# Quadrant packing of the narrow matmuls (router logits, low-rank gate, RMS statistics and their broadcast, attention scores), norm weight folded into Wo, and expert inputs moved to the attention pool

A Trainium2 kernel in Tile, reviewed for correctness before it was run.

## The reference

~~~python
import numpy as np
import jax
import jax.numpy as jnp
def _softmax(x, axis=-1):
    return jax.nn.softmax(x, axis=axis)
def _gelu(x):
    return jax.nn.gelu(x, approximate=True)
def _silu(x):
    return jax.nn.silu(x)
def _sigmoid(x):
    return jax.nn.sigmoid(x)
def _layernorm(x, axis=-1, eps=1e-05):
    m = jnp.mean(x, axis=axis, keepdims=True)
    v = jnp.var(x, axis=axis, keepdims=True)
    return (x - m) / jnp.sqrt(v + eps)
def _scatter_add(tgt, idx, src, axis=0):
    return tgt.at[idx].add(src)
def _segment_sum(src, seg, n):
    return jax.ops.segment_sum(src, seg, n)
kernel_name = 'mk_recurrent_d1_jaxref_r4_78e0d2'
def setup_inputs(seed: int=0):
    np.random.seed(seed)
    _w = jnp.asarray
    def _L0_attn_setup():
        import jax, jax.numpy as jnp
        import numpy as np
        EMBED = 512
        HEADS = 16
        HEAD_DIM = EMBED // HEADS
        CHUNK = 128
        BASE = 10000.0
        EPS = 1e-06
        def _alibi_log_decay(h):
            slopes = 2.0 ** (-8.0 * (jnp.arange(h, dtype=jnp.float32) + 1.0) / h)
            return -slopes
        def _lrpe_rotate(x):
            b, n, h, d = x.shape
            half = d // 2
            theta = BASE ** (-2.0 * jnp.arange(half, dtype=jnp.float32) / d)
            ang = jnp.arange(n, dtype=jnp.float32)[:, None] * theta[None, :]
            cos = jnp.cos(ang)[None, :, None, :]
            sin = jnp.sin(ang)[None, :, None, :]
            x1, x2 = (x[..., :half], x[..., half:])
            return jnp.concatenate([x1 * cos - x2 * sin, x1 * sin + x2 * cos], axis=-1)
        def _lightning_attn(q, k, v, log_lam):
            b, n, h, d = q.shape
            C = CHUNK
            nc = n // C
            qc = q.reshape(b, nc, C, h, d).transpose(1, 0, 2, 3, 4)
            kc = k.reshape(b, nc, C, h, d).transpose(1, 0, 2, 3, 4)
            vc = v.reshape(b, nc, C, h, d).transpose(1, 0, 2, 3, 4)
            i = jnp.arange(C, dtype=jnp.float32)
            diff = i[:, None] - i[None, :]
            D = jnp.where(diff[None] >= 0, jnp.exp(log_lam[:, None, None] * diff[None]), 0.0)
            decay_q = jnp.exp(log_lam[None, :] * (i[:, None] + 1.0))
            decay_k = jnp.exp(log_lam[None, :] * (C - 1.0 - i[:, None]))
            lam_C = jnp.exp(log_lam * C)
            def step(S, qkv):
                qi, ki, vi = qkv
                scores = jnp.einsum('bthd,bshd->bhts', qi, ki) * D[None]
                o_intra = jnp.einsum('bhts,bshd->bthd', scores, vi)
                o_inter = jnp.einsum('bthd,bhde->bthe', qi * decay_q[None, :, :, None], S)
                S_new = lam_C[None, :, None, None] * S + jnp.einsum('bshd,bshe->bhde', ki * decay_k[None, :, :, None], vi)
                return (S_new, o_intra + o_inter)
            S0 = jnp.zeros((b, h, d, d), q.dtype)
            _, o = jax.lax.scan(step, S0, (qc, kc, vc))
            return o.transpose(1, 0, 2, 3, 4).reshape(b, n, h, d)
        def _gated_group_rmsnorm(o, gate, weight):
            b, n, d = o.shape
            x = o * jax.nn.sigmoid(gate)
            xg = x.reshape(b, n, HEADS, HEAD_DIM)
            ms = jnp.mean(xg * xg, axis=-1, keepdims=True)
            xg = xg * jax.lax.rsqrt(ms + EPS)
            return xg.reshape(b, n, d) * weight
        key = jax.random.key(seed)
        ks = jax.random.split(key, 8)
        b, n, d = (2, 512, EMBED)
        std = 0.02
        return {'x': jax.random.normal(ks[0], (b, n, d), jnp.float32), 'Wq': jax.random.normal(ks[1], (d, d), jnp.float32) * std, 'Wk': jax.random.normal(ks[2], (d, d), jnp.float32) * std, 'Wv': jax.random.normal(ks[3], (d, d), jnp.float32) * std, 'Wo': jax.random.normal(ks[4], (d, d), jnp.float32) * std, 'Wg1': jax.random.normal(ks[5], (d, HEAD_DIM), jnp.float32) * std, 'Wg2': jax.random.normal(ks[6], (HEAD_DIM, d), jnp.float32) * std, 'norm_weight': jnp.ones((d,), jnp.float32)}
    _L0_attn_in = _L0_attn_setup()
    def _L0_ffn_setup():
        import jax, jax.numpy as jnp
        import numpy as np
        B, S, D = (1, 512, 512)
        F = 128
        E = 16
        K = 4
        def _swiglu(x, wg, wu, wd):
            return jax.nn.silu(x @ wg) * (x @ wu) @ wd
        key = jax.random.key(seed)
        ks = jax.random.split(key, 10)
        s = 0.02
        return {'hidden_states': jax.random.normal(ks[0], (B, S, D), dtype=jnp.float32), 'gate_w': jax.random.normal(ks[1], (E, D), dtype=jnp.float32) * s, 'Wg': jax.random.normal(ks[2], (E, D, F), dtype=jnp.float32) * s, 'Wu': jax.random.normal(ks[3], (E, D, F), dtype=jnp.float32) * s, 'Wd': jax.random.normal(ks[4], (E, F, D), dtype=jnp.float32) * s, 'sWg': jax.random.normal(ks[5], (D, F), dtype=jnp.float32) * s, 'sWu': jax.random.normal(ks[6], (D, F), dtype=jnp.float32) * s, 'sWd': jax.random.normal(ks[7], (F, D), dtype=jnp.float32) * s, 'shared_gate_w': jax.random.normal(ks[8], (D, 1), dtype=jnp.float32) * s}
    _L0_ffn_in = _L0_ffn_setup()
    _d = {'L0_attn_x': _L0_attn_in['x'], 'L0_attn_Wq': _L0_attn_in['Wq'], 'L0_attn_Wk': _L0_attn_in['Wk'], 'L0_attn_Wv': _L0_attn_in['Wv'], 'L0_attn_Wo': _L0_attn_in['Wo'], 'L0_attn_Wg1': _L0_attn_in['Wg1'], 'L0_attn_Wg2': _L0_attn_in['Wg2'], 'L0_attn_norm_weight': _L0_attn_in['norm_weight'], 'L0_ffn_gate_w': _L0_ffn_in['gate_w'], 'L0_ffn_Wg': _L0_ffn_in['Wg'], 'L0_ffn_Wu': _L0_ffn_in['Wu'], 'L0_ffn_Wd': _L0_ffn_in['Wd'], 'L0_ffn_sWg': _L0_ffn_in['sWg'], 'L0_ffn_sWu': _L0_ffn_in['sWu'], 'L0_ffn_sWd': _L0_ffn_in['sWd'], 'L0_ffn_shared_gate_w': _L0_ffn_in['shared_gate_w']}
    _x0 = _d['L0_attn_x']
    _d['L0_attn_x'] = jax.random.normal(jax.random.fold_in(jax.random.key(seed), 1), (8, 512, 512), dtype=_x0.dtype)
    del _x0
    return _d
def reference(L0_attn_x, L0_attn_Wq, L0_attn_Wk, L0_attn_Wv, L0_attn_Wo, L0_attn_Wg1, L0_attn_Wg2, L0_attn_norm_weight, L0_ffn_gate_w, L0_ffn_Wg, L0_ffn_Wu, L0_ffn_Wd, L0_ffn_sWg, L0_ffn_sWu, L0_ffn_sWd, L0_ffn_shared_gate_w):
    def _L0_attn_ref(x, Wq, Wk, Wv, Wo, Wg1, Wg2, norm_weight):
        import jax, jax.numpy as jnp
        import numpy as np
        EMBED = 512
        HEADS = 16
        HEAD_DIM = EMBED // HEADS
        CHUNK = 128
        BASE = 10000.0
        EPS = 1e-06
        def _alibi_log_decay(h):
            slopes = 2.0 ** (-8.0 * (jnp.arange(h, dtype=jnp.float32) + 1.0) / h)
            return -slopes
        def _lrpe_rotate(x):
            b, n, h, d = x.shape
            half = d // 2
            theta = BASE ** (-2.0 * jnp.arange(half, dtype=jnp.float32) / d)
            ang = jnp.arange(n, dtype=jnp.float32)[:, None] * theta[None, :]
            cos = jnp.cos(ang)[None, :, None, :]
            sin = jnp.sin(ang)[None, :, None, :]
            x1, x2 = (x[..., :half], x[..., half:])
            return jnp.concatenate([x1 * cos - x2 * sin, x1 * sin + x2 * cos], axis=-1)
        def _lightning_attn(q, k, v, log_lam):
            b, n, h, d = q.shape
            C = CHUNK
            nc = n // C
            qc = q.reshape(b, nc, C, h, d).transpose(1, 0, 2, 3, 4)
            kc = k.reshape(b, nc, C, h, d).transpose(1, 0, 2, 3, 4)
            vc = v.reshape(b, nc, C, h, d).transpose(1, 0, 2, 3, 4)
            i = jnp.arange(C, dtype=jnp.float32)
            diff = i[:, None] - i[None, :]
            D = jnp.where(diff[None] >= 0, jnp.exp(log_lam[:, None, None] * diff[None]), 0.0)
            decay_q = jnp.exp(log_lam[None, :] * (i[:, None] + 1.0))
            decay_k = jnp.exp(log_lam[None, :] * (C - 1.0 - i[:, None]))
            lam_C = jnp.exp(log_lam * C)
            def step(S, qkv):
                qi, ki, vi = qkv
                scores = jnp.einsum('bthd,bshd->bhts', qi, ki) * D[None]
                o_intra = jnp.einsum('bhts,bshd->bthd', scores, vi)
                o_inter = jnp.einsum('bthd,bhde->bthe', qi * decay_q[None, :, :, None], S)
                S_new = lam_C[None, :, None, None] * S + jnp.einsum('bshd,bshe->bhde', ki * decay_k[None, :, :, None], vi)
                return (S_new, o_intra + o_inter)
            S0 = jnp.zeros((b, h, d, d), q.dtype)
            _, o = jax.lax.scan(step, S0, (qc, kc, vc))
            return o.transpose(1, 0, 2, 3, 4).reshape(b, n, h, d)
        def _gated_group_rmsnorm(o, gate, weight):
            b, n, d = o.shape
            x = o * jax.nn.sigmoid(gate)
            xg = x.reshape(b, n, HEADS, HEAD_DIM)
            ms = jnp.mean(xg * xg, axis=-1, keepdims=True)
            xg = xg * jax.lax.rsqrt(ms + EPS)
            return xg.reshape(b, n, d) * weight
        b, n, d = x.shape
        q = (x @ Wq).reshape(b, n, HEADS, HEAD_DIM)
        k = (x @ Wk).reshape(b, n, HEADS, HEAD_DIM)
        v = (x @ Wv).reshape(b, n, HEADS, HEAD_DIM)
        q = jax.nn.silu(q)
        k = jax.nn.silu(k)
        q = _lrpe_rotate(q)
        k = _lrpe_rotate(k)
        log_lam = _alibi_log_decay(HEADS)
        o = _lightning_attn(q, k, v, log_lam).reshape(b, n, d)
        gate = x @ Wg1 @ Wg2
        o = _gated_group_rmsnorm(o, gate, norm_weight)
        return o @ Wo
    def _L0_ffn_ref(hidden_states, gate_w, Wg, Wu, Wd, sWg, sWu, sWd, shared_gate_w):
        import jax, jax.numpy as jnp
        import numpy as np
        B, S, D = (1, 512, 512)
        F = 128
        E = 16
        K = 4
        def _swiglu(x, wg, wu, wd):
            return jax.nn.silu(x @ wg) * (x @ wu) @ wd
        bsz, seq_len, dim = hidden_states.shape
        flat = hidden_states.reshape(-1, dim)
        T = flat.shape[0]
        router_logits = flat @ gate_w.T
        router_probs = jax.nn.softmax(router_logits.astype(jnp.float32), axis=-1)
        routing_weights, selected_experts = jax.lax.top_k(router_probs, K)
        routing_weights = routing_weights / routing_weights.sum(axis=-1, keepdims=True)
        routing_weights = routing_weights.astype(hidden_states.dtype)
        comb = jnp.sum(jax.nn.one_hot(selected_experts, E, dtype=flat.dtype) * routing_weights[..., None], axis=1)
        mixed = jnp.zeros_like(flat)
        for e in range(E):
            out_e = _swiglu(flat, Wg[e], Wu[e], Wd[e])
            mixed = mixed + comb[:, e:e + 1] * out_e
        shared = _swiglu(flat, sWg, sWu, sWd)
        shared_gate = jax.nn.sigmoid(flat @ shared_gate_w)
        return (mixed + shared * shared_gate).reshape(bsz, seq_len, dim)
    x = L0_attn_x
    xn = _layernorm(x, axis=-1)
    s = _L0_attn_ref(xn, L0_attn_Wq, L0_attn_Wk, L0_attn_Wv, L0_attn_Wo, L0_attn_Wg1, L0_attn_Wg2, L0_attn_norm_weight)
    g = _silu(_L0_ffn_ref(xn, L0_ffn_gate_w, L0_ffn_Wg, L0_ffn_Wu, L0_ffn_Wd, L0_ffn_sWg, L0_ffn_sWu, L0_ffn_sWd, L0_ffn_shared_gate_w))
    x = x + s * g
    return x
_drawn_inputs = setup_inputs
def setup_inputs(seed=0):
    import zlib
    import numpy as np
    out = dict(_drawn_inputs(seed))
    spreads = {'L0_attn_norm_weight': (1.0, 0.6)}
    factors = {'L0_attn_Wq': 8.0,
     'L0_attn_Wk': 8.0,
     'L0_attn_Wv': 8.0,
     'L0_attn_Wo': 8.0,
     'L0_attn_Wg1': 8.0,
     'L0_attn_Wg2': 8.0,
     'L0_ffn_gate_w': 8.0,
     'L0_ffn_Wg': 8.0,
     'L0_ffn_Wu': 8.0,
     'L0_ffn_Wd': 8.0,
     'L0_ffn_sWg': 8.0,
     'L0_ffn_sWu': 8.0,
     'L0_ffn_sWd': 8.0,
     'L0_ffn_shared_gate_w': 8.0}
    for name, (base, spread) in spreads.items():
        noise = np.random.default_rng([zlib.crc32(name.encode()), seed]).standard_normal(out[name].shape)
        drawn = base * np.exp(spread * noise) if base else spread * noise
        out[name] = jnp.asarray(drawn.astype(out[name].dtype))
    for name, factor in factors.items():
        out[name] = (out[name] * factor).astype(out[name].dtype)
    return out
~~~

## The kernel before

This version passed the check below.

~~~python
from contextlib import ExitStack, nullcontext
import numpy as np
import concourse.bass as bass
import concourse.tile as tile
from concourse import mybir
from concourse._compat import with_exitstack
from concourse.ap import dram_disjoint_views
F32 = mybir.dt.float32
I32 = mybir.dt.int32
U32 = mybir.dt.uint32
AF = mybir.ActivationFunctionType
ALU = mybir.AluOpType
AX = mybir.AxisListType
P = 128
B, N, D = 8, 512, 512
H, HD = 16, 32
G, HG = 4, 4
C = 128
NC = N // C
NT = B * NC
KC = D // P
E, F, TOPK = 16, 128, 4
EA = E + 1
RK = HD
LN_EPS, RMS_EPS = 1e-5, 1e-6
BASE = 10000.0
NB = (B * N * TOPK + E * (P - 1)) // P
WE = KC * 2 * F + D
FIRST = 4
SWAP = [(i + HD // 2) % HD for i in range(HD)]
def shape_constants():
    f = np.float32
    c = {}
    lam = -(f(2.0) ** (f(-8.0) * (np.arange(H, dtype=f) + f(1.0)) / f(H))).astype(f)
    i = np.arange(C, dtype=f)
    diff = i[None, :] - i[:, None]
    dec = np.exp(lam[None, :, None] * np.maximum(diff, f(0.0))[:, None, :])
    c["dmask"] = np.where(diff[:, None, :] >= 0, dec, f(0.0))
    dq = np.exp(lam[:, None] * (i[None, :] + f(1.0)))
    c["dq"] = np.repeat(dq.reshape(G, HG, 1, C), HD, axis=2).reshape(G, P, C).transpose(1, 0, 2)
    c["dk"] = np.exp(lam[None, :] * (f(C) - f(1.0) - i[:, None]))
    lc = np.exp(lam * f(C))
    c["lamc"] = np.repeat(lc.reshape(G, HG, 1), HD, axis=2).reshape(G, P).T
    half = HD // 2
    theta = (f(BASE) ** (f(-2.0) * np.arange(half, dtype=f) / f(HD))).astype(f)
    ang = (np.arange(N, dtype=f)[None, :] * theta[:, None]).astype(f)
    c["cos"] = np.tile(np.cos(ang), (2 * HG, 1))
    c["sin"] = np.tile(np.concatenate([-np.sin(ang), np.sin(ang)], axis=0), (HG, 1))
    c["blk"] = np.kron(np.eye(HG), np.ones((HD, HD)))
    c["ident"] = np.eye(P)
    sel = np.zeros((P, G, H))
    exp = np.zeros((P, G, P))
    for g in range(G):
        for j in range(HG):
            sel[j * HD : (j + 1) * HD, g, g * HG + j] = 1.0 / HD
            exp[g * HG + j, g, j * HD : (j + 1) * HD] = 1.0
    c["sel"], c["exp"] = sel, exp
    c["tri"] = np.triu(np.ones((P, P)), 1)
    c["iota_e"] = np.tile(np.arange(E), (P, 1))
    c["reset"] = np.tile((np.arange(NT) > 0)[None], (P, E)).reshape(P, E * NT)
    out = {k: np.ascontiguousarray(v.reshape(P, -1), dtype=f) for k, v in c.items()}
    out["iota_b"] = np.arange(NB, dtype=f).reshape(1, NB)
    out["token"] = np.ascontiguousarray(
        np.arange(NT)[None, :] * P + np.arange(P)[:, None], dtype=np.int32)
    return out
@with_exitstack
def tile_block(ctx: ExitStack, tc: tile.TileContext, a: dict, out: bass.AP):
    nc = tc.nc
    PSUM = bass.MemoryType.PSUM
    x = a["x"]
    dram = ctx.enter_context(tc.tile_pool(name="dram", bufs=1, space=bass.MemoryType.DRAM))
    const = ctx.enter_context(tc.tile_pool(name="const", bufs=1))
    pp = ctx.enter_context(tc.tile_pool(name="pp", bufs=1, space=PSUM))
    def bank(tag, name):
        return pp.tile([P, 512], F32, tag=tag, name=name, bufs={"a": 4, "m": 2, "d": 2}[tag])
    xn_d = dram.tile([B * N, D], F32, name="xn_d", tag="xn_d")
    xT_d = [dram.tile([P, KC * N], F32, name=f"xT_d{b}", tag=f"xT_d{b}") for b in range(B)]
    sh_d = [dram.tile([N, D], F32, name=f"sh_d{b}", tag=f"sh_d{b}") for b in range(B)]
    s_d = [dram.tile([N, D], F32, name=f"s_d{b}", tag=f"s_d{b}") for b in range(FIRST)]
    y_d = dram.tile([NB * P, D], F32, name="y_d", tag="y_d")
    slot_d = dram.tile([P * NB, 1], I32, name="slot_d", tag="slot_d")
    def load(pool, name, shape, dt=F32):
        t = pool.tile(shape, dt, tag=name, name=name, bufs=1)
        flat = t if len(shape) == 2 else t.rearrange(
            "p a b -> p (a b)" if len(shape) == 3 else "p a b c -> p (a b c)")
        nc.sync.dma_start(flat, a[name])
        return t
    def load_w(pool, name):
        t = pool.tile([P, KC, D], F32, tag=name, name=name, bufs=1)
        nc.sync.dma_start(t, a[name].rearrange("(k p) n -> p k n", p=P))
        return t
    eps_ln = const.tile([P, 1], F32, tag="eps_ln", name="eps_ln")
    nc.vector.memset(eps_ln, LN_EPS)
    eps_rms = const.tile([P, 1], F32, tag="eps_rms", name="eps_rms")
    nc.vector.memset(eps_rms, RMS_EPS)
    left = ExitStack()
    right = ExitStack()
    ctx.enter_context(left)
    ctx.enter_context(right)
    p1 = right.enter_context(tc.tile_pool(name="p1", bufs=1, side="right"))
    xs_of = {}
    def load_x(b):
        t = p1.tile([P, NC, D], F32, tag="x", name=f"x_{b}", bufs=3)
        nc.sync.dma_start(t, x[b].rearrange("(t p) d -> p t d", p=P))
        xs_of[b] = t
    load_x(0)
    ident = load(const, "ident", [P, P])
    rt_w = load(p1, "rt_w", [P, KC, EA])
    load_x(1)
    sw = p1.tile([P, WE], F32, tag="sw", name="sw", bufs=1)
    nc.sync.dma_start(sw, a["experts"][:, E, :])
    iota_e = load(p1, "iota_e", [P, E])
    tri = load(p1, "tri", [P, P])
    reset = load(p1, "reset", [P, E * NT])
    token = load(const, "token", [P, NT], I32)
    iota_b = p1.tile([1, NB], F32, tag="iota_b", name="iota_b")
    nc.sync.dma_start(iota_b, a["iota_b"])
    ones = p1.tile([P, P], F32, tag="ones", name="ones")
    nc.vector.memset(ones, 1.0)
    zero = p1.tile([P, NB], I32, tag="zero", name="zero")
    nc.vector.memset(zero, 0)
    nc.sync.dma_start(slot_d.rearrange("(p n) o -> p (n o)", p=P), zero)
    w4 = const.tile([P, NT, TOPK], F32, tag="w4", name="w4")
    posi = const.tile([P, TOPK, NT], I32, tag="posi", name="posi")
    sp = const.tile([P, NB], I32, tag="slot", name="sp")
    eoff = const.tile([1, NB], I32, tag="eoff", name="eoff")
    idx = p1.tile([P, TOPK, NT], F32, tag="idx", name="idx")
    def first(b):
        if b + 2 < B:
            load_x(b + 2)
        xs = xs_of.pop(b)
        mv = p1.tile([P, NC, 2], F32, tag="mv", name=f"mv_{b}", bufs=2)
        for t in range(NC):
            st = p1.tile([P, 6], F32, tag="st", name=f"st_{b}_{t}", bufs=4)
            nc.vector.bn_stats(st, xs[:, t, :])
            nc.vector.bn_aggr(mv[:, t, :], st)
        rstd = p1.tile([P, NC], F32, tag="rstd", name=f"rstd_{b}", bufs=2)
        nc.scalar.activation(rstd, mv[:, :, 1], AF.Sqrt, bias=eps_ln, scale=1.0)
        nc.vector.reciprocal(rstd, rstd)
        for t in range(NC):
            nc.vector.tensor_scalar(
                xs[:, t, :], xs[:, t, :], mv[:, t, 0:1], rstd[:, t : t + 1],
                ALU.subtract, ALU.mult)
        nc.sync.dma_start(
            xn_d[b * N : (b + 1) * N, :].rearrange("(t p) d -> p t d", p=P), xs)
        xT = p1.tile([P, KC, N], F32, tag="xT1", name=f"xT1_{b}", bufs=2)
        for k in range(KC):
            ps = bank("a", f"psT_{b}_{k}")
            for t in range(NC):
                nc.tensor.transpose(
                    ps[:, t * P : (t + 1) * P], xs[:, t, k * P : (k + 1) * P], ident)
            nc.scalar.copy(xT[:, k, :], ps)
        nc.sync.dma_start(xT_d[b], xT.rearrange("p k n -> p (k n)"))
        pl = bank("a", f"pl_{b}")
        for t in range(NC):
            for k in range(KC):
                nc.tensor.matmul(
                    pl[:, t * EA : (t + 1) * EA], lhsT=xT[:, k, t * P : (t + 1) * P],
                    rhs=rt_w[:, k, :], start=(k == 0), stop=(k == KC - 1))
        lg = p1.tile([P, NC, EA], F32, tag="lg", name=f"lg_{b}", bufs=2)
        nc.vector.tensor_copy(lg.rearrange("p t e -> p (t e)"), pl[:, : NC * EA])
        mx = p1.tile([P, NC, 8], F32, tag="mx", name=f"mx_{b}", bufs=2)
        ix = p1.tile([P, NC, 8], U32, tag="ix", name=f"ix_{b}", bufs=2)
        for t in range(NC):
            nc.vector.max(mx[:, t, :], lg[:, t, :E])
            nc.vector.max_index(ix[:, t, :], mx[:, t, :], lg[:, t, :E])
        bt = slice(b * NC, (b + 1) * NC)
        nc.vector.tensor_copy(
            idx[:, :, bt].rearrange("p r t -> p t r"), ix[:, :, :TOPK])
        e4 = p1.tile([P, NC, TOPK], F32, tag="e4", name=f"e4_{b}", bufs=2)
        nc.vector.tensor_tensor(
            e4, mx[:, :, :TOPK], mx[:, :, 0:1].to_broadcast([P, NC, TOPK]), ALU.subtract)
        nc.scalar.activation(e4, e4, AF.Exp)
        den = p1.tile([P, NC], F32, tag="den", name=f"den_{b}", bufs=2)
        nc.vector.tensor_reduce(den, e4, axis=AX.X, op=ALU.add)
        nc.vector.reciprocal(den, den)
        nc.vector.tensor_tensor(
            w4[:, bt, :], e4, den.unsqueeze(2).to_broadcast([P, NC, TOPK]), ALU.mult)
        sg = p1.tile([P, NC], F32, tag="sg", name=f"sg_{b}", bufs=2)
        nc.scalar.activation(sg, lg[:, :, E], AF.Sigmoid)
        pg = bank("m", f"pg_{b}")
        pu = bank("m", f"pu_{b}")
        for ps, o in ((pg, 0), (pu, F)):
            for k in range(KC):
                nc.tensor.matmul(
                    ps, lhsT=sw[:, k * 2 * F + o : k * 2 * F + o + F], rhs=xT[:, k, :],
                    start=(k == 0), stop=(k == KC - 1))
        sl = p1.tile([P, N], F32, tag="sl", name=f"sl_{b}", bufs=2)
        nc.scalar.activation(sl, pg, AF.Silu)
        h = p1.tile([P, N], F32, tag="h1", name=f"h1_{b}", bufs=2)
        nc.vector.tensor_tensor(h, sl, pu, ALU.mult)
        sh = p1.tile([P, NC, D], F32, tag="sh1", name=f"sh1_{b}", bufs=2)
        for t in range(NC):
            py = bank("d", f"pys_{b}_{t}")
            nc.tensor.matmul(
                py, lhsT=h[:, t * P : (t + 1) * P], rhs=sw[:, KC * 2 * F :],
                start=True, stop=True)
            nc.vector.tensor_scalar(sh[:, t, :], py, sg[:, t : t + 1], None, ALU.mult)
        nc.sync.dma_start(sh_d[b].rearrange("(t p) d -> p t d", p=P), sh)
    def sort():
        oh = p1.tile([P, TOPK, E, NT], F32, tag="oh", name="oh")
        nc.vector.tensor_tensor(
            oh, idx.unsqueeze(2).to_broadcast([P, TOPK, E, NT]),
            iota_e.unsqueeze(1).unsqueeze(3).to_broadcast([P, TOPK, E, NT]), ALU.is_equal)
        mask = p1.tile([P, E, NT], F32, tag="mask", name="mask")
        nc.vector.tensor_tensor(mask, oh[:, 0], oh[:, 1], ALU.add)
        nc.vector.tensor_tensor(mask, mask, oh[:, 2], ALU.add)
        nc.vector.tensor_tensor(mask, mask, oh[:, 3], ALU.add)
        mf = mask.rearrange("p e t -> p (e t)")
        before = bank("a", "before")
        nc.tensor.matmul(before, lhsT=tri, rhs=mf, start=True, stop=True)
        total = bank("a", "total")
        nc.tensor.matmul(total, lhsT=ones, rhs=mf, start=True, stop=True)
        incl = p1.tile([P, E, NT], F32, tag="incl", name="incl")
        fl = incl.rearrange("p e t -> p (e t)")
        nc.vector.tensor_tensor_scan(fl, reset, total, 0.0, ALU.mult, ALU.add)
        ci = p1.tile([P, E], I32, tag="ci", name="ci")
        nc.vector.tensor_scalar(ci, incl[:, :, NT - 1], float(P - 1), None, ALU.add)
        nc.vector.tensor_scalar(ci, ci, 7, None, ALU.logical_shift_right)
        nb = p1.tile([P, E], F32, tag="nb", name="nb")
        nc.vector.tensor_copy(nb, ci)
        end = p1.tile([P, E], F32, tag="end", name="end")
        nc.vector.tensor_tensor_scan(end, ones[:, :E], nb, 0.0, ALU.mult, ALU.add)
        nc.vector.tensor_tensor(nb, end, nb, ALU.subtract)
        nc.vector.tensor_scalar(nb, nb, float(P), None, ALU.mult)
        at = p1.tile([P, E, NT], F32, tag="at", name="at")
        af = at.rearrange("p e t -> p (e t)")
        nc.vector.tensor_tensor(af, fl, total, ALU.subtract)
        nc.vector.tensor_tensor(af, af, before, ALU.add)
        nc.vector.tensor_tensor(at, at, nb.unsqueeze(2).to_broadcast([P, E, NT]), ALU.add)
        for r in range(TOPK):
            nc.vector.tensor_tensor(oh[:, r], oh[:, r], at, ALU.mult)
        pos = p1.tile([P, TOPK, NT], F32, tag="pos", name="pos")
        nc.vector.tensor_reduce(
            pos, oh.rearrange("p r e t -> p r t e"), axis=AX.X, op=ALU.add)
        nc.vector.tensor_copy(posi, pos)
        bl = p1.tile([P, TOPK, NT], I32, tag="bl", name="bl")
        nc.vector.tensor_scalar(bl, posi, 7, None, ALU.logical_shift_right)
        spf = sp[:, : TOPK * NT]
        nc.vector.tensor_scalar(
            spf, posi.rearrange("p r t -> p (r t)"), P - 1, None, ALU.bitwise_and)
        nc.vector.scalar_tensor_tensor(
            spf, spf, float(NB), bl.rearrange("p r t -> p (r t)"), ALU.mult, ALU.add)
        cm = p1.tile([1, NB, E], F32, tag="cm", name="cm")
        nc.vector.tensor_tensor(
            cm, end[:1].unsqueeze(1).to_broadcast([1, NB, E]),
            iota_b.unsqueeze(2).to_broadcast([1, NB, E]), ALU.is_le)
        ef = p1.tile([1, NB], F32, tag="ef", name="ef")
        nc.vector.tensor_reduce(ef, cm, axis=AX.X, op=ALU.add)
        nc.vector.tensor_scalar(eoff, ef, float(E - 1), float(WE), ALU.min, ALU.mult)
    def scatter():
        views = dram_disjoint_views(slot_d, TOPK * NT)
        for i in range(TOPK * NT):
            nc.gpsimd.indirect_dma_start(
                out=views[i],
                out_offset=bass.IndirectOffsetOnAxis(ap=sp[:, i : i + 1], axis=0),
                in_=token[:, i % NT : i % NT + 1], in_offset=None)
        t = const.tile([P, NB], I32, tag="slot", name="slot")
        nc.gpsimd.dma_start(t, slot_d.rearrange("(p n) o -> p (n o)", p=P))
        return t
    for b in range(B):
        first(b)
    sort()
    right.close()
    wk = load_w(const, "wk")
    wq = load_w(const, "wq")
    wv = load_w(const, "wv")
    wg1 = const.tile([P, KC, RK], F32, tag="wg1", name="wg1")
    nc.sync.dma_start(wg1, a["wg1"].rearrange("(k p) r -> p k r", p=P))
    wge = const.tile([RK + H, D], F32, tag="wge", name="wge")
    nc.sync.dma_start(wge[:RK, :], a["wg2"])
    nc.sync.dma_start(wge[RK : RK + H, :], a["exp"][:H, :])
    cos = load(const, "cos", [P, N])
    sin = load(const, "sin", [P, N])
    dk = load(const, "dk", [P, H])
    blk = load(const, "blk", [P, P])
    lamc = load(const, "lamc", [P, G])
    dmask = load(const, "dmask", [P, H, C])
    dq = load(const, "dq", [P, G, C])
    sel = load(const, "sel", [P, G, H])
    nw = load(const, "nw", [P, G])
    wo = load_w(const, "wo")
    on_of = {}
    def attention(b, scr):
        xT = att.tile([P, KC, N], F32, tag="xT", name=f"xT_{b}")
        nc.sync.dma_start(xT.rearrange("p k n -> p (k n)"), xT_d[b])
        v = att.tile([P, NC, D], F32, tag="v", name=f"v_{b}", bufs=2)
        for t in range(NC):
            pv = bank("d", f"pv_{b}_{t}")
            for k in range(KC):
                nc.tensor.matmul(
                    pv, lhsT=xT[:, k, t * P : (t + 1) * P], rhs=wv[:, k, :],
                    start=(k == 0), stop=(k == KC - 1))
            nc.scalar.copy(v[:, t, :], pv)
        yield
        pg1 = bank("a", f"pg1_{b}")
        for k in range(KC):
            nc.tensor.matmul(
                pg1[:RK, :], lhsT=wg1[:, k, :], rhs=xT[:, k, :],
                start=(k == 0), stop=(k == KC - 1))
        g1 = att.tile([RK, N], F32, tag="tmp", name=f"g1_{b}", bufs=3)
        nc.vector.tensor_copy(g1, pg1[:RK, :])
        on = att.tile([P, G, N], F32, tag="on", name=f"on_{b}")
        on_of[b] = on
        for g in range(G):
            p2 = bank("d", f"p2_{b}_{g}")
            nc.tensor.matmul(
                p2, lhsT=wge[:RK, g * P : (g + 1) * P], rhs=g1, start=True, stop=True)
            nc.scalar.activation(on[:, g, :], p2, AF.Sigmoid)
        yield
        for g in range(G):
            gs = slice(g * P, (g + 1) * P)
            rot = []
            for n, w in (("k", wk), ("q", wq)):
                ps = bank("m", f"p{n}_{b}_{g}")
                for k in range(KC):
                    nc.tensor.matmul(
                        ps, lhsT=w[:, k, gs], rhs=xT[:, k, :],
                        start=(k == 0), stop=(k == KC - 1))
                s = att.tile([P, N], F32, tag="tmp", name=f"s{n}_{b}_{g}", bufs=3)
                nc.scalar.activation(s, ps, AF.Silu)
                w_ = att.tile([P, N], F32, tag="tmp", name=f"sw{n}_{b}_{g}", bufs=3)
                nc.vector.stream_shuffle(w_, s, SWAP)
                r = att.tile([P, N], F32, tag=f"{n}T", name=f"{n}T_{b}_{g}", bufs=2)
                nc.gpsimd.tensor_tensor(r, s, cos, ALU.mult)
                nc.vector.tensor_tensor(w_, w_, sin, ALU.mult)
                nc.vector.tensor_tensor(r, r, w_, ALU.add)
                rot.append(r)
            kT, qT = rot
            yield
            pk = bank("a", f"pk_{b}_{g}")
            for c in range(NC - 1):
                nc.tensor.transpose(pk[:, c * P : (c + 1) * P], kT[:, c * C : (c + 1) * C], ident)
            kd = scr.tile([P, NC - 1, HG, HD], F32, tag="kd", name=f"kd_{b}_{g}")
            for c in range(NC - 1):
                nc.vector.tensor_tensor(
                    kd[:, c], pk[:, c * P : (c + 1) * P].rearrange("p (h d) -> p h d", d=HD),
                    dk[:, g * HG : (g + 1) * HG].unsqueeze(2).to_broadcast([P, HG, HD]), ALU.mult)
            pkv = bank("a", f"pkv_{b}_{g}")
            for c in range(NC - 1):
                nc.tensor.matmul(
                    pkv[:, c * P : (c + 1) * P], lhsT=kd[:, c].rearrange("p h d -> p (h d)"),
                    rhs=v[:, c, gs], start=True, stop=True)
            st = scr.tile([P, NC - 1, P], F32, tag="state", name=f"state_{b}_{g}")
            nc.vector.tensor_tensor(
                st, pkv[:, : (NC - 1) * P].rearrange("p (c e) -> p c e", e=P),
                blk.unsqueeze(1).to_broadcast([P, NC - 1, P]), ALU.mult)
            for c in range(1, NC - 1):
                nc.vector.scalar_tensor_tensor(
                    st[:, c], st[:, c - 1], lamc[:, g : g + 1], st[:, c], ALU.mult, ALU.add)
            qd = scr.tile([P, NC - 1, C], F32, tag="qd", name=f"qd_{b}_{g}")
            nc.gpsimd.tensor_tensor(
                qd, qT[:, C:].rearrange("p (c t) -> p c t", t=C),
                dq[:, g].unsqueeze(1).to_broadcast([P, NC - 1, C]), ALU.mult)
            sc = []
            for j in range(HG):
                hs = slice(j * HD, (j + 1) * HD)
                ps = bank("a", f"ps_{b}_{g}_{j}")
                for c in range(NC):
                    cs = slice(c * C, (c + 1) * C)
                    nc.tensor.matmul(ps[:, cs], lhsT=kT[hs, cs], rhs=qT[hs, cs], start=True, stop=True)
                s = scr.tile([P, NC, C], F32, tag="sc", name=f"sc_{b}_{g}_{j}", bufs=4)
                nc.vector.tensor_tensor(
                    s, ps.rearrange("p (c t) -> p c t", t=C),
                    dmask[:, g * HG + j].unsqueeze(1).to_broadcast([P, NC, C]), ALU.mult)
                sc.append(s)
            yield
            po = bank("a", f"po_{b}_{g}")
            for c in range(NC):
                cs = slice(c * C, (c + 1) * C)
                if c:
                    nc.tensor.matmul(
                        po[:, cs], lhsT=st[:, c - 1], rhs=qd[:, c - 1], start=True, stop=False)
                for j in range(HG):
                    h = g * HG + j
                    nc.tensor.matmul(
                        po[j * HD : (j + 1) * HD, cs], lhsT=v[:, c, h * HD : (h + 1) * HD],
                        rhs=sc[j][:, c], start=(c == 0), stop=True)
            nc.vector.tensor_tensor(on[:, g, :], po, on[:, g, :], ALU.mult)
            yield
        hr = slice(RK, RK + H)
        pr = bank("a", f"pr_{b}")
        for g in range(G):
            sq = att.tile([P, N], F32, tag="tmp", name=f"sq_{b}_{g}", bufs=3)
            nc.scalar.activation(sq, on[:, g, :], AF.Square)
            nc.tensor.matmul(pr[hr, :], lhsT=sel[:, g, :], rhs=sq, start=(g == 0), stop=(g == G - 1))
        rs = att.tile([RK + H, N], F32, tag="tmp", name=f"rs_{b}", bufs=3)
        nc.scalar.activation(rs[hr, :], pr[hr, :], AF.Sqrt, bias=eps_rms[hr], scale=1.0)
        nc.vector.reciprocal(rs[hr, :], rs[hr, :])
        for g in range(G):
            pb = bank("a", f"pb_{b}_{g}")
            nc.tensor.matmul(
                pb, lhsT=wge[hr, g * P : (g + 1) * P], rhs=rs[hr, :], start=True, stop=True)
            nc.vector.scalar_tensor_tensor(
                on[:, g, :], on[:, g, :], nw[:, g : g + 1], pb, ALU.mult, ALU.mult)
        yield
    def project(b, t):
        pw = bank("d", f"pw_{b}_{t}")
        for g in range(G):
            nc.tensor.matmul(
                pw, lhsT=on_of[b][:, g, t * P : (t + 1) * P], rhs=wo[:, g, :],
                start=(g == 0), stop=(g == G - 1))
        return pw
    att = ctx.enter_context(tc.tile_pool(name="att", bufs=1, side="left"))
    scr1 = left.enter_context(tc.tile_pool(name="scr1", bufs=1, side="left"))
    exps = right.enter_context(
        tc.tile_pool(name="exps", bufs=1, side="right", reuse_waits="tile"))
    wexp = exps.tile([P, EA - 1, WE], F32, tag="wexp", name="wexp")
    wflat = wexp.rearrange("p e w -> p (e w)")
    slot = None
    for b in range(FIRST):
        for _ in attention(b, scr1):
            pass
        if b == 0:
            slot = scatter()
            for e in range(E):
                nc.sync.dma_start(wexp[:, e, :], a["experts"][:, e, :])
        for t in range(NC):
            pw = project(b, t)
            s = att.tile([P, D], F32, tag="tmp", name=f"so_{b}_{t}", bufs=3)
            nc.scalar.copy(s, pw)
            nc.sync.dma_start(s_d[b][t * P : (t + 1) * P, :], s)
    left.close()
    blkp = left.enter_context(
        tc.tile_pool(name="blkp", bufs=1, side="left", reuse_waits="tile"))
    xg_of, xt_of, off_of, h_of, hT_of, done = {}, {}, {}, {}, {}, []
    def gather(i):
        xg = blkp.tile([P, D], F32, tag="xg", name=f"xg_{i}", bufs=3)
        nc.gpsimd.indirect_dma_start(
            out=xg, out_offset=None, in_=xn_d,
            in_offset=bass.IndirectOffsetOnAxis(ap=slot[:, i : i + 1], axis=0))
        xg_of[i] = xg
    def transpose_x(i):
        with tc.issue_after(done[-1]) if done else nullcontext():
            _, (off_of[i],) = nc.values_load_multi_w_load_instructions(
                eoff[0:1, i : i + 1], engines=[mybir.EngineType.PE], min_val=0,
                max_val=(E - 1) * WE, bass_reorder=False,
                skip_runtime_bounds_check_because="sort() takes the minimum with the last place")
        xg = xg_of.pop(i)
        pt = bank("a", f"pt_{i}")
        for k in range(KC):
            nc.tensor.transpose(
                pt[:, k * P : (k + 1) * P], xg[:, k * P : (k + 1) * P], ident)
        xt = blkp.tile([P, KC, P], F32, tag="xt", name=f"xt_{i}", bufs=3)
        nc.scalar.copy(xt.rearrange("p k t -> p (k t)"), pt)
        xt_of[i] = xt
    def gate_up(i):
        off = off_of[i]
        xt = xt_of.pop(i)
        pg = bank("m", f"pgu_{i}")
        for k in range(KC):
            nc.tensor.matmul(
                pg[:, : 2 * F], lhsT=xt[:, k, :], rhs=wflat[:, bass.ds(off + k * 2 * F, 2 * F)],
                start=(k == 0), stop=(k == KC - 1))
        sl = blkp.tile([P, F], F32, tag="sl", name=f"slb_{i}")
        nc.scalar.activation(sl, pg[:, :F], AF.Silu)
        h = blkp.tile([P, F], F32, tag="h", name=f"hb_{i}")
        nc.vector.tensor_tensor(h, sl, pg[:, F : 2 * F], ALU.mult)
        h_of[i] = h
    def transpose_h(i):
        ph = bank("a", f"ph_{i}")
        done.append(nc.tensor.transpose(ph[:, :P], h_of.pop(i), ident).ins)
        hT = blkp.tile([F, P], F32, tag="hT", name=f"hT_{i}")
        nc.vector.tensor_copy(hT, ph[:, :P])
        hT_of[i] = hT
    def down(i):
        py = bank("d", f"py_{i}")
        nc.tensor.matmul(
            py, lhsT=hT_of.pop(i), rhs=wflat[:, bass.ds(off_of.pop(i) + KC * 2 * F, D)],
            start=True, stop=True)
        y = att.tile([P, D], F32, tag="tmp", name=f"y_{i}", bufs=3)
        nc.vector.tensor_copy(y, py)
        nc.sync.dma_start(y_d[i * P : (i + 1) * P, :], y)
    for i in range(3):
        gather(i)
    for i in range(2):
        transpose_x(i)
    for i in range(NB + 1):
        if i < NB:
            gate_up(i)
        if i + 2 < NB:
            transpose_x(i + 2)
        if i + 3 < NB:
            gather(i + 3)
        if i:
            down(i - 1)
        if i < NB:
            transpose_h(i)
    left.close()
    right.close()
    scr2 = left.enter_context(
        tc.tile_pool(name="scr2", bufs=1, side="left", reuse_waits="tile"))
    comb = right.enter_context(
        tc.tile_pool(name="comb", bufs=1, side="right", reuse_waits="tile"))
    def fetch(b, t):
        g = b * NC + t
        m = comb.tile([P, D], F32, tag="m", name=f"m_{b}_{t}", bufs=10)
        nc.sync.dma_start(m, sh_d[b][t * P : (t + 1) * P, :])
        ys = []
        for r in range(TOPK):
            yg = comb.tile([P, D], F32, tag="yg", name=f"yg_{b}_{t}_{r}", bufs=12)
            nc.gpsimd.indirect_dma_start(
                out=yg, out_offset=None, in_=y_d,
                in_offset=bass.IndirectOffsetOnAxis(ap=posi[:, r, g : g + 1], axis=0))
            ys.append(yg)
        s = None
        if b < FIRST:
            s = comb.tile([P, D], F32, tag="s", name=f"s_{b}_{t}", bufs=3)
            nc.sync.dma_start(s, s_d[b][t * P : (t + 1) * P, :])
        return b, t, m, ys, s
    def mixture(b, t, m, ys, s):
        for r in range(TOPK):
            nc.vector.scalar_tensor_tensor(
                m, ys[r], w4[:, b * NC + t, r : r + 1], m, ALU.mult, ALU.add)
        nc.scalar.activation(m, m, AF.Silu)
        if s is not None:
            last(b, t, m, s)
        else:
            m_of[b, t] = m
    def last(b, t, m, s):
        xo = comb.tile([P, D], F32, tag="xo", name=f"xo_{b}_{t}", bufs=5)
        nc.sync.dma_start(xo, x[b, t * P : (t + 1) * P, :])
        nc.vector.tensor_tensor(m, m, s, ALU.mult)
        nc.gpsimd.tensor_tensor(xo, xo, m, ALU.add)
        nc.sync.dma_start(out[b, t * P : (t + 1) * P, :], xo)
    m_of = {}
    for b in range(FIRST, B):
        tiles = [(q, t) for t in range(NC) for q in (b, b - FIRST)]
        n_of, fetched = 15, []
        for i, _ in enumerate(attention(b, scr2)):
            while fetched and fetched[0][0] + 3 <= i:
                mixture(*fetched.pop(0)[1])
            while tiles and (len(fetched) < 3) and i * 8 >= (8 - len(tiles)) * (n_of - 4):
                fetched.append((i, fetch(*tiles.pop(0))))
        for q in tiles:
            fetched.append((0, fetch(*q)))
        for f in fetched:
            mixture(*f[1])
        for t in range(NC):
            last(b, t, m_of.pop((b, t)), project(b, t))
    right.close()
    left.close()
def kernel(
    L0_attn_x, L0_attn_Wq, L0_attn_Wk, L0_attn_Wv, L0_attn_Wo, L0_attn_Wg1, L0_attn_Wg2,
    L0_attn_norm_weight, L0_ffn_gate_w, L0_ffn_Wg, L0_ffn_Wu, L0_ffn_Wd, L0_ffn_sWg, L0_ffn_sWu,
    L0_ffn_sWd, L0_ffn_shared_gate_w,
):
    import concourse.bacc as bacc
    from concourse.bass_utils import run_bass_kernel_spmd
    def arr(v):
        return np.asarray(v)
    def by_rows(w):
        w = arr(w)
        lead = w.shape[:-2]
        return np.moveaxis(w.reshape(*lead, KC, P, F), -3, -2)
    def side_by_side(g, u, d):
        gu = np.concatenate([by_rows(g), by_rows(u)], axis=-1)
        return np.concatenate([gu.reshape(*gu.shape[:-2], KC * 2 * F), arr(d)], axis=-1)
    routed = side_by_side(L0_ffn_Wg, L0_ffn_Wu, L0_ffn_Wd)
    shared = side_by_side(L0_ffn_sWg, L0_ffn_sWu, L0_ffn_sWd)
    experts = np.concatenate([routed, shared[None]], axis=0).transpose(1, 0, 2)
    rt = np.concatenate([arr(L0_ffn_gate_w).T, arr(L0_ffn_shared_gate_w)], axis=1)
    given = {
        "x": arr(L0_attn_x), "wq": arr(L0_attn_Wq), "wk": arr(L0_attn_Wk), "wv": arr(L0_attn_Wv),
        "wo": arr(L0_attn_Wo), "wg1": arr(L0_attn_Wg1), "wg2": arr(L0_attn_Wg2),
        "nw": arr(L0_attn_norm_weight).reshape(G, P).T,
        "rt_w": rt.reshape(KC, P, EA).transpose(1, 0, 2).reshape(P, KC * EA),
        "experts": experts,
        **shape_constants(),
    }
    nc = bacc.Bacc("TRN2", target_bir_lowering=False, num_devices=1)
    arrays, aps = {}, {}
    for name, v in given.items():
        v = np.ascontiguousarray(v)
        arrays[f"in_{name}"] = v
        aps[name] = nc.dram_tensor(
            f"in_{name}", v.shape, mybir.dt.from_np(v.dtype), kind="ExternalInput").ap()
    out = nc.dram_tensor("out_0", (B, N, D), F32, kind="ExternalOutput").ap()
    with tile.TileContext(nc) as tc:
        tile_block(tc, aps, out)
    r = run_bass_kernel_spmd(nc, [arrays], core_ids=[0])
    return r.results[0]["out_0"]
~~~

## The change

The change makes better use of the 128×128 PE array where a matmul had only 16 to 32 output columns or contraction rows. Router logits, the first gate projection and the RMS sums each write all four 32-partition quadrants of one bank. The score and RMS-broadcast matmuls alternate over the four row groups, each with its own bank. The norm weight is multiplied into `wo` once, and `xt` borrows the idle `kT`/`qT` slots so that SBUF still fits.

~~~diff
--- before.py
+++ after.py
@@ -21,8 +21,9 @@
 KC = D // P
 E, F, TOPK = 16, 128, 4
 EA = E + 1
 RK = HD
+Q = 32
 LN_EPS, RMS_EPS = 1e-5, 1e-6
 BASE = 10000.0
 NB = (B * N * TOPK + E * (P - 1)) // P
 WE = KC * 2 * F + D
@@ -47,19 +48,21 @@
     c["cos"] = np.tile(np.cos(ang), (2 * HG, 1))
     c["sin"] = np.tile(np.concatenate([-np.sin(ang), np.sin(ang)], axis=0), (HG, 1))
     c["blk"] = np.kron(np.eye(HG), np.ones((HD, HD)))
     c["ident"] = np.eye(P)
-    sel = np.zeros((P, G, H))
-    exp = np.zeros((P, G, P))
+    sel = np.zeros((P, G, Q))
+    exp = np.zeros((H, G, P))
     for g in range(G):
         for j in range(HG):
             sel[j * HD : (j + 1) * HD, g, g * HG + j] = 1.0 / HD
             exp[g * HG + j, g, j * HD : (j + 1) * HD] = 1.0
-    c["sel"], c["exp"] = sel, exp
+    c["sel"] = sel
+    c["fold"] = np.tile(np.eye(Q)[:, :EA], (P // Q, 1))
     c["tri"] = np.triu(np.ones((P, P)), 1)
     c["iota_e"] = np.tile(np.arange(E), (P, 1))
     c["reset"] = np.tile((np.arange(NT) > 0)[None], (P, E)).reshape(P, E * NT)
     out = {k: np.ascontiguousarray(v.reshape(P, -1), dtype=f) for k, v in c.items()}
+    out["exp"] = exp.reshape(H, D).astype(f)
     out["iota_b"] = np.arange(NB, dtype=f).reshape(1, NB)
     out["token"] = np.ascontiguousarray(
         np.arange(NT)[None, :] * P + np.arange(P)[:, None], dtype=np.int32)
     return out
@@ -104,9 +107,10 @@
         nc.sync.dma_start(t, x[b].rearrange("(t p) d -> p t d", p=P))
         xs_of[b] = t
     load_x(0)
     ident = load(const, "ident", [P, P])
-    rt_w = load(p1, "rt_w", [P, KC, EA])
+    rt_w = load(p1, "rt_w", [P, KC, Q])
+    fold = load(p1, "fold", [P, EA])
     load_x(1)
     sw = p1.tile([P, WE], F32, tag="sw", name="sw", bufs=1)
     nc.sync.dma_start(sw, a["experts"][:, E, :])
     iota_e = load(p1, "iota_e", [P, E])
@@ -150,14 +154,20 @@
                 nc.tensor.transpose(
                     ps[:, t * P : (t + 1) * P], xs[:, t, k * P : (k + 1) * P], ident)
             nc.scalar.copy(xT[:, k, :], ps)
         nc.sync.dma_start(xT_d[b], xT.rearrange("p k n -> p (k n)"))
+        plT = bank("a", f"plT_{b}")
+        for k in range(KC):
+            nc.tensor.matmul(
+                plT[k * Q : (k + 1) * Q, :], lhsT=rt_w[:, k, :], rhs=xT[:, k, :],
+                start=True, stop=True)
+        lT = p1.tile([P, N], F32, tag="lT", name=f"lT_{b}", bufs=1)
+        nc.vector.tensor_copy(lT, plT)
         pl = bank("a", f"pl_{b}")
         for t in range(NC):
-            for k in range(KC):
-                nc.tensor.matmul(
-                    pl[:, t * EA : (t + 1) * EA], lhsT=xT[:, k, t * P : (t + 1) * P],
-                    rhs=rt_w[:, k, :], start=(k == 0), stop=(k == KC - 1))
+            nc.tensor.matmul(
+                pl[:, t * EA : (t + 1) * EA], lhsT=lT[:, t * P : (t + 1) * P], rhs=fold,
+                start=True, stop=True)
         lg = p1.tile([P, NC, EA], F32, tag="lg", name=f"lg_{b}", bufs=2)
         nc.vector.tensor_copy(lg.rearrange("p t e -> p (t e)"), pl[:, : NC * EA])
         mx = p1.tile([P, NC, 8], F32, tag="mx", name=f"mx_{b}", bufs=2)
         ix = p1.tile([P, NC, 8], U32, tag="ix", name=f"ix_{b}", bufs=2)
@@ -264,23 +274,22 @@
     right.close()
     wk = load_w(const, "wk")
     wq = load_w(const, "wq")
     wv = load_w(const, "wv")
-    wg1 = const.tile([P, KC, RK], F32, tag="wg1", name="wg1")
-    nc.sync.dma_start(wg1, a["wg1"].rearrange("(k p) r -> p k r", p=P))
-    wge = const.tile([RK + H, D], F32, tag="wge", name="wge")
-    nc.sync.dma_start(wge[:RK, :], a["wg2"])
-    nc.sync.dma_start(wge[RK : RK + H, :], a["exp"][:H, :])
+    wg1 = load(const, "wg1", [P, P // Q, KC // 2, Q])
+    wge = load(const, "wge", [P, D])
     cos = load(const, "cos", [P, N])
     sin = load(const, "sin", [P, N])
     dk = load(const, "dk", [P, H])
     blk = load(const, "blk", [P, P])
     lamc = load(const, "lamc", [P, G])
     dmask = load(const, "dmask", [P, H, C])
     dq = load(const, "dq", [P, G, C])
-    sel = load(const, "sel", [P, G, H])
+    sel = load(const, "sel", [P, G, Q])
     nw = load(const, "nw", [P, G])
     wo = load_w(const, "wo")
+    for g in range(G):
+        nc.vector.tensor_scalar(wo[:, g, :], wo[:, g, :], nw[:, g : g + 1], None, ALU.mult)
     on_of = {}
     def attention(b, scr):
         xT = att.tile([P, KC, N], F32, tag="xT", name=f"xT_{b}")
         nc.sync.dma_start(xT.rearrange("p k n -> p (k n)"), xT_d[b])
@@ -293,20 +302,21 @@
                     start=(k == 0), stop=(k == KC - 1))
             nc.scalar.copy(v[:, t, :], pv)
         yield
         pg1 = bank("a", f"pg1_{b}")
-        for k in range(KC):
-            nc.tensor.matmul(
-                pg1[:RK, :], lhsT=wg1[:, k, :], rhs=xT[:, k, :],
-                start=(k == 0), stop=(k == KC - 1))
-        g1 = att.tile([RK, N], F32, tag="tmp", name=f"g1_{b}", bufs=3)
-        nc.vector.tensor_copy(g1, pg1[:RK, :])
+        for i in range(KC // 2):
+            for q in range(P // Q):
+                nc.tensor.matmul(
+                    pg1[q * Q : (q + 1) * Q, :], lhsT=wg1[:, q, i, :],
+                    rhs=xT[:, q // 2 * 2 + i, :], start=(i == 0), stop=(i == KC // 2 - 1))
+        g1 = att.tile([P, N], F32, tag="tmp", name=f"g1_{b}", bufs=3)
+        nc.vector.tensor_copy(g1, pg1)
         on = att.tile([P, G, N], F32, tag="on", name=f"on_{b}")
         on_of[b] = on
         for g in range(G):
             p2 = bank("d", f"p2_{b}_{g}")
             nc.tensor.matmul(
-                p2, lhsT=wge[:RK, g * P : (g + 1) * P], rhs=g1, start=True, stop=True)
+                p2, lhsT=wge[:, g * P : (g + 1) * P], rhs=g1, start=True, stop=True)
             nc.scalar.activation(on[:, g, :], p2, AF.Sigmoid)
         yield
         for g in range(G):
             gs = slice(g * P, (g + 1) * P)
@@ -352,14 +362,17 @@
             nc.gpsimd.tensor_tensor(
                 qd, qT[:, C:].rearrange("p (c t) -> p c t", t=C),
                 dq[:, g].unsqueeze(1).to_broadcast([P, NC - 1, C]), ALU.mult)
             sc = []
+            pss = [bank("a", f"ps_{b}_{g}_{j}") for j in range(HG)]
+            for c in range(NC):
+                cs = slice(c * C, (c + 1) * C)
+                for j in range(HG):
+                    hs = slice(j * HD, (j + 1) * HD)
+                    nc.tensor.matmul(
+                        pss[j][:, cs], lhsT=kT[hs, cs], rhs=qT[hs, cs], start=True, stop=True)
             for j in range(HG):
-                hs = slice(j * HD, (j + 1) * HD)
-                ps = bank("a", f"ps_{b}_{g}_{j}")
-                for c in range(NC):
-                    cs = slice(c * C, (c + 1) * C)
-                    nc.tensor.matmul(ps[:, cs], lhsT=kT[hs, cs], rhs=qT[hs, cs], start=True, stop=True)
+                ps = pss[j]
                 s = scr.tile([P, NC, C], F32, tag="sc", name=f"sc_{b}_{g}_{j}", bufs=4)
                 nc.vector.tensor_tensor(
                     s, ps.rearrange("p (c t) -> p c t", t=C),
                     dmask[:, g * HG + j].unsqueeze(1).to_broadcast([P, NC, C]), ALU.mult)
@@ -377,23 +390,30 @@
                         po[j * HD : (j + 1) * HD, cs], lhsT=v[:, c, h * HD : (h + 1) * HD],
                         rhs=sc[j][:, c], start=(c == 0), stop=True)
             nc.vector.tensor_tensor(on[:, g, :], po, on[:, g, :], ALU.mult)
             yield
-        hr = slice(RK, RK + H)
         pr = bank("a", f"pr_{b}")
         for g in range(G):
             sq = att.tile([P, N], F32, tag="tmp", name=f"sq_{b}_{g}", bufs=3)
             nc.scalar.activation(sq, on[:, g, :], AF.Square)
-            nc.tensor.matmul(pr[hr, :], lhsT=sel[:, g, :], rhs=sq, start=(g == 0), stop=(g == G - 1))
-        rs = att.tile([RK + H, N], F32, tag="tmp", name=f"rs_{b}", bufs=3)
-        nc.scalar.activation(rs[hr, :], pr[hr, :], AF.Sqrt, bias=eps_rms[hr], scale=1.0)
-        nc.vector.reciprocal(rs[hr, :], rs[hr, :])
+            for c in range(NC):
+                nc.tensor.matmul(
+                    pr[c * Q : (c + 1) * Q, :C], lhsT=sel[:, g, :], rhs=sq[:, c * C : (c + 1) * C],
+                    start=(g == 0), stop=(g == G - 1))
+        rs = att.tile([P, C], F32, tag="tmp", name=f"rs_{b}", bufs=3)
+        nc.scalar.activation(rs, pr[:, :C], AF.Sqrt, bias=eps_rms, scale=1.0)
+        nc.vector.reciprocal(rs, rs)
+        pbs = [bank("a", f"pb_{b}_{c}") for c in range(NC)]
         for g in range(G):
-            pb = bank("a", f"pb_{b}_{g}")
-            nc.tensor.matmul(
-                pb, lhsT=wge[hr, g * P : (g + 1) * P], rhs=rs[hr, :], start=True, stop=True)
-            nc.vector.scalar_tensor_tensor(
-                on[:, g, :], on[:, g, :], nw[:, g : g + 1], pb, ALU.mult, ALU.mult)
+            for c in range(NC):
+                cq = slice(c * Q, c * Q + H)
+                nc.tensor.matmul(
+                    pbs[c][:, g * C : (g + 1) * C], lhsT=wge[cq, g * P : (g + 1) * P],
+                    rhs=rs[cq, :], start=True, stop=True)
+        for c in range(NC):
+            oc = on[:, :, c * C : (c + 1) * C]
+            nc.vector.tensor_tensor(
+                oc, oc, pbs[c].rearrange("p (g t) -> p g t", t=C), ALU.mult)
         yield
     def project(b, t):
         pw = bank("d", f"pw_{b}_{t}")
         for g in range(G):
@@ -440,9 +460,9 @@
         pt = bank("a", f"pt_{i}")
         for k in range(KC):
             nc.tensor.transpose(
                 pt[:, k * P : (k + 1) * P], xg[:, k * P : (k + 1) * P], ident)
-        xt = blkp.tile([P, KC, P], F32, tag="xt", name=f"xt_{i}", bufs=3)
+        xt = att.tile([P, KC, P], F32, tag="qT" if i % 2 else "kT", name=f"xt_{i}", bufs=2)
         nc.scalar.copy(xt.rearrange("p k t -> p (k t)"), pt)
         xt_of[i] = xt
     def gate_up(i):
         off = off_of[i]
@@ -558,17 +578,30 @@
         return np.concatenate([gu.reshape(*gu.shape[:-2], KC * 2 * F), arr(d)], axis=-1)
     routed = side_by_side(L0_ffn_Wg, L0_ffn_Wu, L0_ffn_Wd)
     shared = side_by_side(L0_ffn_sWg, L0_ffn_sWu, L0_ffn_sWd)
     experts = np.concatenate([routed, shared[None]], axis=0).transpose(1, 0, 2)
-    rt = np.concatenate([arr(L0_ffn_gate_w).T, arr(L0_ffn_shared_gate_w)], axis=1)
+    rt = np.zeros((D, Q), dtype=np.float32)
+    rt[:, :E] = arr(L0_ffn_gate_w).T
+    rt[:, E:EA] = arr(L0_ffn_shared_gate_w)
     given = {
         "x": arr(L0_attn_x), "wq": arr(L0_attn_Wq), "wk": arr(L0_attn_Wk), "wv": arr(L0_attn_Wv),
-        "wo": arr(L0_attn_Wo), "wg1": arr(L0_attn_Wg1), "wg2": arr(L0_attn_Wg2),
+        "wo": arr(L0_attn_Wo),
         "nw": arr(L0_attn_norm_weight).reshape(G, P).T,
-        "rt_w": rt.reshape(KC, P, EA).transpose(1, 0, 2).reshape(P, KC * EA),
+        "rt_w": rt.reshape(KC, P, Q).transpose(1, 0, 2).reshape(P, KC * Q),
         "experts": experts,
         **shape_constants(),
     }
+    half, exp = RK // 2, given.pop("exp")
+    wg1 = np.zeros((P, P // Q, KC // 2, Q), dtype=np.float32)
+    wge = np.zeros((P // Q, Q, D), dtype=np.float32)
+    for q in range(P // Q):
+        r = slice(q % 2 * half, (q % 2 + 1) * half)
+        for i in range(KC // 2):
+            k = q // 2 * 2 + i
+            wg1[:, q, i, H:] = arr(L0_attn_Wg1)[k * P : (k + 1) * P, r]
+        wge[q, :H], wge[q, H:] = exp, arr(L0_attn_Wg2)[r]
+    given["wg1"] = wg1.reshape(P, -1)
+    given["wge"] = wge.reshape(P, D)
     nc = bacc.Bacc("TRN2", target_bir_lowering=False, num_devices=1)
     arrays, aps = {}, {}
     for name, v in given.items():
         v = np.ascontiguousarray(v)
~~~

## The check

The check is the build for the chip, then a run in the instruction-level simulator with its race detector on. The run must end, and the outputs must be finite and agree with the reference within bounds. The ways it can end:

A. it passes
B. a data race: two accesses to the same memory (SBUF, PSUM or DRAM) that nothing orders, a PSUM bank conflict among them
C. a semaphore race: a wait that different increments can meet, or an increment or clear that is not ordered with a wait and can change what the wait sees
D. deadlock or hang: instructions wait on each other for ever, whether the build finds the cycle, the simulator stops, or the run times out
E. NaN or inf turns up in an output or on the way
F. wrong values: finite, but they differ from the reference by more than the check allows
G. a read of memory that was never written or still holds another tile's data, or an access out of bounds
H. the build refuses the kernel: no space, an operand or instruction that the hardware rules do not allow, or a check of the builder such as low-precision accumulation
I. the chip stops the program with an error

## The review, before the run

**Open accumulation groups in one bank (least trusted).** `pr[c * Q : (c + 1) * Q, :C]` runs four groups at once, with `start=(g == 0)` and `c` innermost. `pg1` does the same with `i` outside `q`. If a start cleared the whole bank, group `c=1` would wipe the bits of `c=0`, and `g=1` would overwrite instead of add. The Trainium skill's PSUM page says that a first matmul clears the bank only on the quadrants it writes. Every output here is exactly 32 partitions at a multiple of 32, so the groups are independent. `plT` and `pl` start and stop every matmul, so nothing accumulates there.

**Row groups against banks.** In the score loop `pss[j]` is written only from rows `j*32..`. In the broadcast, `pbs[c]` is written only from rows `c*32..c*32+15`. Within either loop, no bank receives two row tiles. K=32 at partition 96 and K=16 at partition 32 both occur in the old kernel.

**PSUM slots.** Tag `a` has 4 banks. `pss` needs all four, but `pk` and `pkv` have already been read by `kd` and `st`. `pbs` needs four, and `pr` has already been read into `rs`. In program order neither waits on a later instruction. The totals are 4+2+2 = 8 banks.

**`xt` in `kT`/`qT`.** Even blocks use `kT` and odd blocks `qT`, two slots each, and every tile is 2048 bytes. `transpose_x(i + 2)` follows `gate_up(i)`, so at most two tiles of one tag are live. Attention for b=4 takes these tags later in program order, so no cycle forms.

**SBUF bytes per partition.**
- `const` grows by 768 (`wg1` +512, `sel` +256) to about 54208.
- `att` is 47104, `scr1` 12800 and `wexp` 98304.
- The peak is about 212416, under about 208 KiB.
- The old peak, with `blkp` at 13824, was about 212672, so the new one is 256 lower.
- `p1` gains about 2.4 KB (mainly `lT`) and reaches about 106 KB beside `const`, which fits.

**`scr2` over a smaller `blkp`.** `blkp` is now 7680 bytes, so part of `scr2` lies on bytes last used by `scr1`. The `scr1` tiles are last read by `pkv` matmuls (`kd`) or `po` matmuls (the others) on PE. `kd`, `state` and `sc` of b=4 wait on later PE results. `qd` waits on `qT`, whose slot is freed by later `gate_up` matmuls. Order holds even apart from the pool's own waits.

**Router layout.** `plT` row `k*32+e` holds the partial logit of chunk k. `fold` is four stacked copies of `eye(32)[:, :17]`, so `lT.T @ fold` sums the four. Columns 17..31 of `rt` are zero. `pl` keeps its token and expert layout.

**Gate layout.** For q, `rhs=xT[:, q // 2 * 2 + i, :]` matches the host's `k = q // 2 * 2 + i`, and the rank half is `q % 2`. Output rows `q*32+16..31` carry the half-sums, and rows `q*32..+15` are exact zeros. Those zeros meet the `exp` rows of `wge` and add nothing. The sum over q gives `x @ Wg1 @ Wg2`.

**RMS layout.** `sel` columns 16..31 are zero, so the spare rows of `rs` become 1/sqrt(1e-6), which is finite and unread. All of `pr[:, :C]` is written before the Sqrt. `pbs[c]` columns `g*C` match the `"p (g t) -> p g t"` view against `on[:, :, c*C:...]`.

**Norm weight.** `nw[p, g]` is weight `g*128+p`, and `wo[:, g, :]` holds rows `g*128+p`. The scaling precedes every `project`, and Tile tracks the write.

**Host.** `exp` is popped and no longer loaded. `wg1` is 4-D and takes the last branch of `load`. Shapes and float32 agree.

**Numerics.** Logits change only in summation order. A top-4 swap needs a gap near 1e-6 against logits with a spread of about 3.6, which is unlikely over 4096 tokens.

A 0.89, B 0.015, C 0.005, D 0.015, E 0.005, F 0.03, G 0.01, H 0.025, I 0.005

Forecast: A

## The result

The version passed the check. It also gave the right result on a Trainium2 chip.

## Which parts matter

Each of these was run through the same check:

- the change without its part at lines 154 to 283 (from `pl = bank("a", f"pl_{b}")`) of the kernel before: was refused by the build ("AssertionError: matmul output free dimension mismatch: expected 32 (rhs free dimension), but got 17 /   line 608, in kernel: tile_block(tc, aps, out) /   line 266, in tile_block: first(b)")
- the change without its part at lines 297 to 308 (from `for k in range(KC):`) of the kernel before: was refused by the build ("AssertionError: matmul output partition dimension mismatch: expected 64 (lhsT free dimension), but got 32 /   line 612, in kernel: tile_block(tc, aps, out) /   line 431, in tile_block: for _ in attention(b, scr1):")
- the change without its part at lines 356 to 395 (from `for j in range(HG):`) of the kernel before: was refused by the build ("AssertionError: matmul output partition dimension mismatch: expected 32 (lhsT free dimension), but got 16 /   line 603, in kernel: tile_block(tc, aps, out) /   line 422, in tile_block: for _ in attention(b, scr1):")

## Why

The version passed and gave the right result on the chip. The author's review forecast A. The riskiest places hold as follows.

**Open groups in one bank.** `pr[c * Q : (c + 1) * Q, :C]` keeps four accumulation groups open at once, because `c` is the inner loop and `start=(g == 0)` applies to each `c`. The same holds for `pg1`, where `q` is inside `i`. A first matmul clears the written-bits of its bank only on the 32-partition quadrants that it writes (the Trainium skill, "PSUM — Partial Sum Buffer"). With `Q = 32`, each group owns exactly one quadrant. Had two groups shared a quadrant, the second start would have cleared the first group's bits too, and the groups would no longer be independent (not run).

**Padding to a full quadrant.** `nc.vector.tensor_copy(lT, plT)`, `nc.vector.tensor_copy(g1, pg1)` and the Sqrt on `pr[:, :C]` read all 128 partitions. They may do so because `rt`, `sel` and `wg1` are padded with zero columns, so every row is written. `fold` has zero rows for the spare logits and `wge[q, :H]` meets exact zeros in `g1`. In the simulator, unwritten rows would hold NaN or would still belong to an earlier tile, and the read would be refused (not run).

**Row groups and banks.** In the score loop, `pss[j]` is written only from partitions `j * HD` to `j * HD + 31`, and `pbs[c]` only from row group `c`. Within either loop, no bank takes writes from two row tiles. One shared bank for all `j` would have broken this (not run).

**Four banks of tag `a`.** `pss` and `pbs` each take all four. The earlier holders `pg1`, `pk`, `pkv`, `po` and `pr` are released by `g1`, `kd`, `st`, the product into `on` and the Sqrt, which all come earlier in the code. The later `po` waits for `sc` products that are also earlier. The order has no cycle.

**SBUF space and reuse.** The tiles of `const` grow by 768 bytes per partition. With `xt` still in `blkp`, the sum of `const`, `att`, `blkp` and `wexp` would be 54208 + 47104 + 13824 + 98304 = 213440 bytes, above about 208 KiB. Moving `xt` to tags `kT` and `qT` brings the peak to 212416, during `scr1`. In code order `gate_up(i)` reads `xt_i` before `transpose_x(i + 2)` writes the next tile of that tag, so two slots suffice.

**Folded weight.** Scaling row `g*128+p` of `wo` by `nw[p, g]` equals scaling `on` on the same index. The scaling stands before every `project`, and the tracked write orders the two.

**What the runs with a part left out show.** All three were refused by the build on shapes: 32 against 17, 64 against 32, and 32 against 16. They show that the new weight layouts and the code that reads them must change together. They say nothing about ordering or written-bits, since none of them reached the simulator.

**Not settled.** `blkp` is now smaller than `scr2`, so some `scr2` bytes were last used by `scr1`. No race was reported, but the evidence does not show whether the pool's own waits or the chain through later PE results gives that order. No run tests the `xt` move alone. The top-4 choice was checked only on the inputs that were drawn.

## On a chip

A simulator pass alone would leave open how the PE's row tiles and the quadrant-wise written-bits behave on silicon, where the skill's PSUM page says a bank collision or a cleared group can give wrong numbers. Here the version also gave the right result on a Trainium2 chip, which covers the runs made; speed was not shown.

## The review in hindsight

The forecast was right. The step that decided it was the count of quadrants: "Every output here is exactly 32 partitions at a multiple of 32, so the groups are independent." The space argument was also sound, because the new peak lies below that of a kernel that had already passed.

There are two small gaps. The review supported the new row tiles by saying that "K=32 at partition 96 and K=16 at partition 32 both occur in the old kernel", yet `wge[cq, ...]` also uses K=16 at partitions 0, 64 and 96, which the old kernel did not. It also noted the zero padding mainly as a value question: it said that all of `pr[:, :C]` is written before the Sqrt, but did not say that the padding is what makes the full-width reads of `plT`, `pg1` and `pr` legal. Neither changed the outcome.

## What to carry to other kernels

When several accumulation groups are interleaved in one PSUM bank, check that each owns whole 32-partition quadrants, since a first matmul clears bits by bank and quadrant. When small-K matmuls are spread over row groups, give each row group its own bank and count the slots of that tag against the earlier holders in code order. When a weight is padded or laid out anew, change every reader of it at the same time; three partial versions here were refused by the build on exactly that. Check also that the padding leaves no row unwritten that a full-width read will touch.
